# Cross-attention and a ternary-weight GELU feed-forward block over four batches

A Trainium2 kernel in raw Bass, and a series of changes to it. Each change is traced through the code, then its result is given.

For each of four batches the kernel projects the context into `qkT`, forms scores, takes a softmax, applies the result to the layer-normalised input, adds a residual, and then runs a feed-forward block whose weights are quantised to -1, 0 and 1. The sync and scalar engines issue the loads. The tensor engine does the matmuls and transposes into eight PSUM banks, `ps_t[0]` to `ps_t[3]` and `ps_e[0]` to `ps_e[3]`. The scalar engine does the exponentials, GELUs and high fp16 halves, the vector engine the reductions, low halves and residuals, and the gpsimd engine the normalisations and weight rounding. Every bank and many of the buffers are used several times, and the order between engines comes only from hand-counted semaphores such as `qk_ready`, `qkT_done`, `bank_read` and `total_read`.

## The inputs

The reference program's inputs, by name, type and shape:

~~~text
x: float32 [4, 512, 512]
ctx_1024: float32 [4, 512, 256]
L0_xattn_Wq: float32 [128, 256]
L0_xattn_bq: float32 [128]
L0_xattn_Wk: float32 [128, 256]
L0_xattn_bk: float32 [128]
L0_ffn_w1: float32 [2048, 512]
L0_ffn_b1: float32 [2048]
L0_ffn_w2: float32 [512, 2048]
L0_ffn_b2: float32 [512]
~~~

## The kernel

This version passes the check below. Parts that the changes do not touch are left out, as marked.

~~~python
from contextlib import ExitStack
import concourse.bass as bass
from concourse import mybir
from concourse.alu_op_type import AluOpType as ALU
ACT = mybir.ActivationFunctionType
AX = mybir.AxisListType
F32 = mybir.dt.float32
F16 = mybir.dt.float16
U8 = mybir.dt.uint8
I32 = mybir.dt.int32
LN_SCALE = 2.0 ** 10
PROB_SCALE = 2.0 ** 15
HIDDEN_TOP = 2.0 ** 14
LN_EPS = 1e-5
QUANT_EPS = 1e-8
WARM_UP = 10
ROUND = 1.5 * 2.0 ** 23
def xattn_ffn(nc, x, ctx_in, Wq, bq, Wk, bk, w1, b1, w2, b2, out):
    B, L, D = x.shape
    C = ctx_in.shape[2]
    H = Wq.shape[0]
    F = w1.shape[0]
    P = 128
    NT = L // P
    NC = C // P
    ND = D // P
    NF = F // P
    Q = 4
    R = P // Q
    NCH = 8
    WN = F * D // P
    CH = WN // NCH
    GROUPS = NF // 4
    EARLY = 2
    LAST = B - 1
    B1, W1, W2 = 0, 1, 2
    assert ctx_in.shape[1] == L and D == L and H == P and D == ND * P and B == 4
    with ExitStack() as stack:
        def sb(name, shape, dt=F32):
            return stack.enter_context(nc.sbuf_tensor(name, shape, dt))
        def sem(name):
            return stack.enter_context(nc.semaphore(name))
# ... lines 43 to 59 left out
        WT = sb("WT", [P, 2, NC, H])
# ... lines 61 to 92 left out
        ST = 2 * NT * D
# ... lines 94 to 97 left out
        N_TERNARY = 4
        def x2_stage(b):
            return lo_stage[:, 0] if b == 0 else w1_stage[:, b % 2]
        def xn_stage(b):
            return w2_stage[:, 0]
        def probs_stage(b):
            return w2_stage[:, 1]
        def stage_tile(stage, v, t):
            return stage[:, v].rearrange("p (j t m) -> p t j m", j=ND, t=NT)[:, t]
        def x2_stage_tile(b, v, t):
            return x2_stage(b)[:, v].rearrange("p (h j t m) -> p h t j m", h=2, j=ND, t=NT // 2)[:, t // 2, t % 2]
        def by_blocks(tile):
            return tile.rearrange("p (j m) -> p j m", j=ND)
        turned = [w1T[:].rearrange("p k j f -> p (k j f)"), gT_hi[:].rearrange("p k t -> p (k t)"),
                  w2_flat.bitcast(F16)[:, 2 * ST:4 * ST]]
        def turned_half(b, n):
            return turned[min(b, EARLY)][:, n * ST:(n + 1) * ST].rearrange("p (v j t) -> p v j t", v=2, j=ND)
        def xnT(b):
            return turned_half(b, 0)
        def probsT(b):
            return turned_half(b, 1)
        ps_t = [stack.enter_context(nc.psum_tensor(f"ps_t{i}", [P, L], F32)) for i in range(4)]
        ps_e = [stack.enter_context(nc.psum_tensor(f"ps_e{i}", [P, L], F32)) for i in range(4)]
# ... lines 121 to 130 left out
        ident_zero, ident_done = sem("ident_zero"), sem("ident_done")
        rstd_done, xn_done = sem("rstd_done"), sem("xn_done")
        rstd2_done, x2n_done = sem("rstd2_done"), sem("x2n_done")
        scaled, rounded = sem("scaled"), sem("rounded")
        probs_done, b2_added = sem("probs_done"), sem("b2_added")
        WT_ready, b1T_ready, total_ready = sem("WT_ready"), sem("b1T_ready"), sem("total_ready")
        ctx0T_ready = sem("ctx0T_ready")
        qk_ready, scores_ready = sem("qk_ready"), sem("scores_ready")
        xnT_ready, probsT_ready, attn_ready = sem("xnT_ready"), sem("probsT_ready"), sem("attn_ready")
        hidden_ready, y_ready = sem("hidden_ready"), sem("y_ready")
        WT_done, qkT_done, exp_done, abs_done = sem("WT_done"), sem("qkT_done"), sem("exp_done"), sem("abs_done")
        probsT_hi_done, xnT_hi_done = sem("probsT_hi_done"), sem("xnT_hi_done")
        x2_hi_done, xn_hi_done, probs_hi_done = sem("x2_hi_done"), sem("xn_hi_done"), sem("probs_hi_done")
        gelu_done, gT_hi_done = sem("gelu_done"), sem("gT_hi_done")
        zeros_done, ones_done = sem("zeros_done"), sem("ones_done")
        ln_step, ln2_step, minus_half_done = sem("ln_step"), sem("ln2_step"), sem("minus_half_done")
        xn0_read = sem("xn0_read")
        ctx0T_done = sem("ctx0T_done")
        ctxT_ready, b1_col_done, b1_abs_done = sem("ctxT_ready"), sem("b1_col_done"), sem("b1_abs_done")
        stats_done, mv_done = sem("stats_done"), sem("mv_done")
        stats2_done, mv2_done = sem("stats2_done"), sem("mv2_done")
        max_done, inv_done, x2_done, y_done = sem("max_done"), sem("inv_done"), sem("x2_done"), sem("y_done")
        b1_total_read = sem("b1_total_read")
        abs_row_done, total_read, inv_scale_done = sem("abs_row_done"), sem("total_read"), sem("inv_scale_done")
        tern_done = sem("tern_done")
        bound_step, h_scale_done = sem("bound_step"), sem("h_scale_done")
        x2_lo_done, xn_lo_done, probs_lo_done = sem("x2_lo_done"), sem("xn_lo_done"), sem("probs_lo_done")
        bank_read = [sem(f"bank_read{j}") for j in range(4)]
        N_PROBS0, N_XN1, N_PROBS1 = 0, 1, 2
        def n_hidden(b, g):
            return 3 + GROUPS * b + g
        def xn_bank(b, j):
            return ps_e[j] if b == 0 else ps_t[j]
        def qk_bank(b, s):
            if b == 0:
                return ps_t[2 + s]
            return ps_t[s] if b <= EARLY else ps_e[s]
        def scores_bank(b, t):
            return ps_e[t] if b <= EARLY else ps_e[t % 2]
        def chunk_source(m, c):
            if m == 0:
                return w1_flat[:, c * CH:(c + 1) * CH]
            return w2_raw[:, :, 2 * P * c:2 * P * (c + 1)]
        def chunk_whole(m, c):
            src = chunk_source(m, c)
            if m == 0:
                return src.bitcast(F16)[:, 0:CH]
            return src.bitcast(F16)[:, :, 0:2 * P]
        HALVES = (slice(0, D // 2), slice(D // 2, D))
        LAST_BANKS = (ps_e[3], ps_e[0])
        def y_bank(b, t):
            return ps_e[t] if b == 0 else ps_e[2 + t % 2]
        def attn_bank(b, t):
            return ps_e[t] if b < EARLY else ps_e[t % 2]
# ... lines 185 to 187 left out
        w_views = [w1.rearrange("(k p) d -> p k d", p=P), w2.rearrange("(j p) f -> p j f", p=P)]
        b1_view = b1.rearrange("(k c) -> k c", k=NF)
        raws = [w1_raw, w2_raw]
        block = stack.enter_context(nc.Block())
        @block.sync
        def _(sp):
            def load_ctx0():
                rows = ctx_in[0].rearrange("(t p) c -> p t c", p=P)
                for h in range(2):
                    sp.dma_start(ctx0_rows[:, 2 * h:2 * h + 2], rows[:, 2 * h:2 * h + 2]).then_inc(ctx0_here[h], 16)
            def load_ctx(b):
                sp.wait_ge(ctxT_ready, b)
                for q in range(Q):
                    sp.dma_start(ctx_sb[q * R:(q + 1) * R], ctx_view[b, q]).then_inc(ctx_here, 16)
            def load_x(b):
                sp.dma_start(x_sb[:, b], x_tiles[b]).then_inc(x_here[b], 16)
            def load_w(m, h):
                n = raws[m].shape[1] // 4
                for i in (2 * h, 2 * h + 1):
                    sp.dma_start(raws[m][:, i * n:(i + 1) * n, :], w_views[m][:, i * n:(i + 1) * n, :]).then_inc(w_here[m][h], 16)
            def turn(dst, stage, v, here):
                sp.dma_start_transpose(dst[:, v].rearrange("p j (t k) -> p (j t) k", t=NT), stage[:, v]).then_inc(here, 16)
            def turn_x2(b):
                if b >= 2:
                    sp.wait_ge(hidden_ready, NF * (b - 1))
                for v, done in enumerate((x2_hi_done, x2_lo_done)):
                    sp.wait_ge(done, NT * (b + 1))
                    sp.dma_start_transpose(x2T[:, b % 2, v].rearrange("p h j (t k) -> p (h j t) k", k=P),
                                           x2_stage(b)[:, v]).then_inc(x2T_here[b], 16)
            def turn_first_x2(h):
                for v, done in enumerate((x2_hi_done, x2_lo_done)):
                    sp.wait_ge(done, NT // 2 * (h + 1))
                    sp.dma_start_transpose(x2T[:, 0, v, h].rearrange("p j (t k) -> p (j t) k", k=P),
                                           x2_stage(0)[:, v, h * NT * D // 2:(h + 1) * NT * D // 2]).then_inc(x2T_here[0], 16)
            def turn_xn(b):
                if b > EARLY:
                    sp.wait_ge(attn_ready, NT * b)
                sp.wait_ge(xn_hi_done, NT * (b - EARLY + 1))
                turn(xnT(b), xn_stage(b), 0, xnT_here[b - EARLY])
                sp.wait_ge(xn_lo_done, NT * (b - EARLY + 1))
                turn(xnT(b), xn_stage(b), 1, xnT_here[b - EARLY])
            def turn_probs(b):
                sp.wait_ge(probs_hi_done, NT * (b - EARLY + 1))
                turn(probsT(b), probs_stage(b), 0, probsT_here[b - EARLY])
                sp.wait_ge(probs_lo_done, NT * (b - EARLY + 1))
                turn(probsT(b), probs_stage(b), 1, probsT_here[b - EARLY])
            def turn_w1(c):
                sp.wait_ge(tern_done, c + 1)
                sp.dma_start_transpose(w1T[:, 2 * c:2 * c + 2].rearrange("p k j f -> p (k j) f"),
                                       chunk_whole(0, c)).then_inc(w1T_here[c], 16)
            def turn_w2(c):
                if c == 0:
                    for n in range(NCH // 2):
                        sp.wait_ge(w1T_here[n], 16)
                sp.wait_ge(tern_done, NCH + c + 1)
                sp.dma_start_transpose(w2T[:, 2 * c:2 * c + 2].rearrange("p k (j e) -> p (k j) e", j=ND),
                                       w2_ternary[:, c % N_TERNARY]).then_inc(w2T_here[c], 16)
            def store(b, tiles=range(NT)):
                for t in tiles:
                    sp.wait_ge(y_done, NT * b + t + 1)
                    sp.dma_start(out_tiles[b, :, t], x_sb[:, b, t]).then_inc(out_done, 16)
            load_ctx0()
            sp.dma_start(bqk[:, 0:1], bq.rearrange("(p a) -> p a", a=1)).then_inc(bqk_here, 16)
            sp.dma_start(bqk[:, 1:2], bk.rearrange("(p a) -> p a", a=1)).then_inc(bqk_here, 16)
            load_x(0)
            load_ctx(1)
            load_x(1)
            load_w(0, 0)
            load_w(0, 1)
            load_w(1, 0)
            load_w(1, 1)
            load_ctx(2)
            sp.dma_start(b2_sb[:], b2.rearrange("(a d) -> a d", a=1).to_broadcast([P, D])).then_inc(b2_here, 16)
            load_x(2)
            load_x(3)
# ... lines 263 to 287 left out
            def inverse_std(c, ve, r, step, n, done):
                pool.wait_ge(step, 2 * n + 2)
                nc.gpsimd.tensor_tensor(r[:, c], ve[:, c], minus_half[:, c], ALU.pow).then_inc(done, 1)
                pool.wait_ge(done, n + 1)
            def layernorm(b):
                inverse_std(slice(0, NT), var_eps, rstd, ln_step, b, rstd_done)
                if 0 < b <= EARLY:
                    pool.wait_ge(xnT_ready, ND * b)
                elif b > EARLY:
                    pool.wait_ge(xn_hi_done, NT * (b - EARLY))
                    pool.wait_ge(xn_lo_done, NT * (b - EARLY))
                for t in range(NT):
                    nc.gpsimd.tensor_scalar(xn[:, t], x_sb[:, b, t], neg_mean[:, t:t + 1], rstd[:, t:t + 1],
                                            ALU.add, ALU.mult).then_inc(xn_done, 1)
# ... lines 302 to 312 left out
            def normalise_probs(b):
                for t in range(NT):
                    pool.wait_ge(inv_done, NT * b + t + 1)
                    nc.gpsimd.tensor_scalar(probs[:, t], probs[:, t], row_inv[:, t:t + 1], PROB_SCALE,
                                            ALU.mult, ALU.mult).then_inc(probs_done, 1)
            def add_b2(b):
                if b == 0:
                    pool.wait_ge(b2_here, 16)
                for t in range(NT):
                    pool.wait_ge(x2n_done, NT * b + t + 1)
                    nc.gpsimd.tensor_tensor(x_sb[:, b, t], x_sb[:, b, t], b2_sb[:], ALU.add).then_inc(b2_added, 1)
            def round_weights(m):
                pool.wait_ge(inv_scale_done, m + 1)
                for c in range(NCH):
                    src = chunk_source(m, c)
                    nc.gpsimd.tensor_scalar(src, src, inv_scale[:, m:m + 1], ROUND, ALU.mult,
                                            ALU.add).then_inc(scaled, 1)
                    pool.wait_ge(scaled, NCH * m + c + 1)
                    nc.gpsimd.tensor_scalar(chunk_whole(m, c), src, -ROUND, 1.0, ALU.add,
                                            ALU.mult).then_inc(rounded, 1)
# ... lines 333 to 352 left out
            normalise_probs(3)
            add_b2(2)
            layernorm2(3)
            add_b2(3)
        @block.tensor
        def _(pe):
            def first_projection():
                for h in range(2):
                    pe.wait_ge(ctx0_here[h], 16)
                    for k in range(NC):
                        for t in (2 * h, 2 * h + 1):
                            mm = nc.tensor.transpose(ps_t[k][:, t * P:(t + 1) * P], ctx0_columns[:, t, k], ident[:])
                        if h == 1:
                            mm.then_inc(ctx0T_ready, 1)
                pe.wait_ge(WT_done, 1)
                pe.wait_ge(ctx0T_done, 1)
                for s in (1, 0):
                    nc.tensor.matmul(qk_bank(0, s)[:], WT[:, s, 0], ctxT[:, 0], start=True, stop=False)
                pe.wait_ge(ctxT_ready, 1)
                for s in (1, 0):
                    nc.tensor.matmul(qk_bank(0, s)[:], WT[:, s, 1], ctxT[:, 1], start=False,
                                     stop=True).then_inc(qk_ready, 1)
            def project(b, free):
                pe.wait_ge(ctxT_ready, b + 1)
                for s in range(2):
                    free(s)
                    for k in range(NC):
                        mm = nc.tensor.matmul(qk_bank(b, s)[:], WT[:, s, k], ctxT[:, k], start=(k == 0),
                                              stop=(k == NC - 1))
                    mm.then_inc(qk_ready, 1)
            def scores(b, tiles, free):
                pe.wait_ge(qkT_done, 2 * b + 3 if b else 2)
                for t in tiles:
                    free(t)
                    nc.tensor.matmul(scores_bank(b, t)[:], qkT[:, 0, t * P:(t + 1) * P], qkT[:, 1], start=True,
                                     stop=True).then_inc(scores_ready, 1)
            def turn_xn(b):
                pe.wait_ge(xn_done, NT * b + NT)
                for j in range(ND):
                    if b:
                        pe.wait_ge(bank_read[j], N_XN1)
                    else:
                        pe.wait_ge(exp_done, j + 1)
                    for t in range(NT):
                        mm = nc.tensor.transpose(xn_bank(b, j)[:, t * P:(t + 1) * P], xn[:, t, j * P:(j + 1) * P], ident[:])
                    mm.then_inc(xnT_ready, 1)
            def turn_probs(b):
                pe.wait_ge(probs_done, NT * b + NT)
                for j in range(NT):
                    if b:
                        pe.wait_ge(bank_read[j], N_PROBS1)
                    elif j < 2:
                        pe.wait_ge(qkT_done, 3 + j + 1)
                    elif j == 2:
                        pe.wait_ge(b1_col_done, 1)
                    for t in range(NT):
                        mm = nc.tensor.transpose(ps_t[j][:, t * P:(t + 1) * P], probs[:, t, j * P:(j + 1) * P], ident[:])
                    mm.then_inc(probsT_ready, 1)
            def total(m, bank):
                pe.wait_ge(ones_done, 1)
                pe.wait_ge(abs_row_done, m + 1)
                nc.tensor.matmul(bank[:, 0:1], ones[:], abs_row[:, m:m + 1], start=True, stop=True).then_inc(total_ready, 1)
            def attend(b, free, tiles):
                for t in tiles:
                    free(t)
                    for n, (u, v) in enumerate(((0, 0), (1, 0), (0, 1))):
                        for j in range(NT):
                            if t == 0 and b < EARLY:
                                if n == 0 and j == 0:
                                    pe.wait_ge(xnT_hi_done, ND * b + ND)
                                if n == 0:
                                    pe.wait_ge(probsT_hi_done, NT * b + j + 1)
                                if n == 1 and b == 0:
                                    pe.wait_ge(xn0_read, j + 1)
                                if n == 1 and b == 1:
                                    pe.wait_ge(bank_read[j], N_XN1 + 1)
                                if n == 2:
                                    pe.wait_ge(bank_read[j], (N_PROBS1 if b else N_PROBS0) + 1)
                            if t == 0 and b >= EARLY and n == 0 and j == 0:
                                pe.wait_ge(xnT_here[b - EARLY], 32)
                                pe.wait_ge(probsT_here[b - EARLY], 32)
                            mm = nc.tensor.matmul(attn_bank(b, t)[:], xnT(b)[:, u, j, t * P:(t + 1) * P],
                                                  probsT(b)[:, v, j], start=(n == 0 and j == 0),
                                                  stop=(n == 2 and j == NT - 1))
                    mm.then_inc(attn_ready, 1)
            def hidden(b, g):
                if g == 0:
                    pe.wait_ge(x2T_here[b], 32 if b else 64)
                for t in range(4):
                    if b == 0 and t % 2 == 0:
                        pe.wait_ge(w1T_here[2 * g + t // 2], 16)
                    if b == 0 and g == 0 and t == 2:
                        pe.wait_ge(b1_total_read, 1)
                    if b == 0 and g == 0 and t == 3:
                        pe.wait_ge(total_read, W2)
                    pe.wait_ge(bank_read[t], n_hidden(b, g))
                    k = g * 4 + t
                    for v in range(2):
                        for j in range(ND):
                            mm = nc.tensor.matmul(ps_t[t][:], w1T[:, k, j], x2T[:, b % 2, v, :, j],
                                                  start=(v == 0 and j == 0), stop=(v == 1 and j == ND - 1))
                    mm.then_inc(hidden_ready, 1)
            def first_output():
                for k in range(NF):
                    if k % 2 == 0:
                        pe.wait_ge(w2T_here[k // 2], 16)
                    pe.wait_ge(bank_read[k % 4], n_hidden(0, k // 4) + 1)
                    for t in range(NT):
                        if k == 0:
                            pe.wait_ge(exp_done, NT * EARLY + t + 1)
                        for part in (gT_hi, gT_lo):
                            mm = nc.tensor.matmul(y_bank(0, t)[:], part[:, k, t * P:(t + 1) * P], w2T[:, k],
                                                  start=(k == 0 and part is gT_hi), stop=(k == NF - 1 and part is gT_lo))
                        if k == NF - 1:
                            mm.then_inc(y_ready, 1)
            def output(b, t):
                pe.wait_ge(y_done, NT * b + t - 1)
                for k in range(NF):
                    if t == 0:
                        pe.wait_ge(bank_read[k % 4], n_hidden(b, k // 4) + 1)
                    for part in (gT_hi, gT_lo):
                        mm = nc.tensor.matmul(y_bank(b, t)[:], part[:, k, t * P:(t + 1) * P], w2T[:, k],
                                              start=(k == 0 and part is gT_hi), stop=(k == NF - 1 and part is gT_lo))
                mm.then_inc(y_ready, 1)
            def last_output(half, columns):
                for k in range(NF):
                    for part in (gT_hi, gT_lo):
                        mm = nc.tensor.matmul(LAST_BANKS[half][:, columns], part[:, k, (NT - 1) * P:NT * P],
                                              w2T[:, k, columns], start=(k == 0 and part is gT_hi),
                                              stop=(k == NF - 1 and part is gT_lo))
                mm.then_inc(y_ready, 1)
            pe.wait_ge(zeros_done, 1)
            for _ in range(WARM_UP):
                nc.tensor.matmul(ps_e[0][:], gT_lo[:, 0, 0:P], gT_lo[:, 0], start=True, stop=True)
            pe.wait_ge(ident_done, 1)
            pe.wait_ge(W_here, 16 * 2)
            for s in range(2):
                for k in range(NC):
                    mm = nc.tensor.transpose(ps_e[2][:, (2 * s + k) * P:(2 * s + k + 1) * P],
                                             W_columns[:, s, k], ident[:])
            mm.then_inc(WT_ready, 1)
            first_projection()
            def free(t):
                if t == 1:
                    pe.wait_ge(qkT_done, 3)
            scores(0, range(NT), free)
            project(1, lambda k: None)
            pe.wait_ge(b1_here, 16)
            nc.tensor.transpose(ps_t[2][:, 0:NF], b1_rows[:], ident[0:NF, 0:NF]).then_inc(b1T_ready, 1)
            turn_xn(0)
            turn_probs(0)
            scores(1, range(NT), lambda t: pe.wait_ge(xn0_read, t + 1))
            turn_xn(1)
            attend(0, lambda t: pe.wait_ge(exp_done, NT + t + 1), [0, 1])
            turn_probs(1)
            attend(0, lambda t: pe.wait_ge(exp_done, NT + t + 1), [2, 3])
            attend(1, lambda t: pe.wait_ge(x2_done, t + 1), [0])
            pe.wait_ge(bank_read[2], N_PROBS1 + 1)
            total(B1, ps_t[2])
            pe.wait_ge(bank_read[3], N_PROBS1 + 1)
            total(W1, ps_t[3])
            attend(1, lambda t: pe.wait_ge(x2_done, t + 1), [1, 2])
            project(2, lambda s: pe.wait_ge(bank_read[s], N_PROBS1 + 1))
            attend(1, lambda t: pe.wait_ge(x2_done, t + 1), [3])
            pe.wait_ge(total_read, W1)
            total(W2, ps_t[3])
            scores(2, range(NT), lambda t: pe.wait_ge(x2_done, NT + t + 1))
            def scores_free(b):
                def free(t):
                    if t >= 2:
                        pe.wait_ge(exp_done, NT * b + t - 1)
                return free
            def attend_free(b):
                def free(t):
                    if b == EARLY and t < 2:
                        pe.wait_ge(y_done, t + 1)
                    elif t < 2:
                        pe.wait_ge(exp_done, NT * b + t + 3)
                    else:
                        pe.wait_ge(x2_done, NT * b + t - 1)
                return free
            for g in range(GROUPS):
# ... lines 535 to 560 left out
            for half, columns in enumerate(HALVES):
                if half == 0:
                    pe.wait_ge(y_done, NT * LAST + 2)
                else:
                    pe.wait_ge(x2_done, NT * B)
                last_output(half, columns)
        @block.scalar
        def _(act):
            def copy_first_qk():
                for s, columns, n in ((1, slice(0, L), 1), (0, slice(0, P), 2), (0, slice(P, L), 2)):
                    act.wait_ge(qk_ready, n)
                    nc.scalar.activation(qkT[:, s, columns], qk_bank(0, s)[:, columns], ACT.Identity,
                                         bias=bqk[:, s:s + 1]).then_inc(qkT_done, 1)
            def copy_qk(b):
                for s in range(2):
                    act.wait_ge(qk_ready, 2 * b + s + 1)
                    nc.scalar.activation(qkT[:, s], qk_bank(b, s)[:], ACT.Identity,
                                         bias=bqk[:, s:s + 1]).then_inc(qkT_done, 1)
            def exps(b, tiles=range(NT)):
                for t in tiles:
                    act.wait_ge(max_done, NT * b + t + 1)
                    nc.scalar.activation(probs[:, t], scores_bank(b, t)[:], ACT.Exp, bias=row_max[:, t:t + 1],
                                         accum_out=row_sum[:, t:t + 1]).then_inc(exp_done, 1)
            def high_turned_probs(b):
                for j in range(NT):
                    act.wait_ge(probsT_ready, NT * b + j + 1)
                    nc.scalar.copy(probsT(b)[:, 0, j], ps_t[j][:]).then_inc(probsT_hi_done, 1)
            def high_turned_xn(b):
                for j in range(ND):
                    act.wait_ge(xnT_ready, ND * b + j + 1)
                    nc.scalar.copy(xnT(b)[:, 0, j], xn_bank(b, j)[:]).then_inc(xnT_hi_done, 1)
            def high_x2(b, tiles=range(NT)):
# ... lines 593 to 603 left out
            def high_xn(b):
                if b == EARLY:
                    act.wait_ge(tern_done, 2 * NCH)
                else:
                    act.wait_ge(xnT_here[0], 32)
                    act.wait_ge(probsT_here[0], 32)
                for t in range(NT):
                    act.wait_ge(xn_done, NT * b + t + 1)
                    nc.scalar.copy(stage_tile(xn_stage(b), 0, t), by_blocks(xn[:, t])).then_inc(xn_hi_done, 1)
            def high_probs(b):
                for t in range(NT):
                    act.wait_ge(probs_done, NT * b + t + 1)
                    nc.scalar.copy(stage_tile(probs_stage(b), 0, t), by_blocks(probs[:, t])).then_inc(probs_hi_done, 1)
            def sum_abs(m, chunks):
                flat = raws[m][:].rearrange("p a b -> p (a b)")
                for c in chunks:
                    if c % (NCH // 2) == 0:
                        act.wait_ge(w_here[m][c // (NCH // 2)], 16 * 2)
                    if m or c:
                        act.wait_ge(abs_done, NCH * m + c)
                    nc.scalar.activation(abs_out[:], flat[:, c * CH:(c + 1) * CH], ACT.Abs,
                                         accum_out=abs_sum[:, m, c:c + 1]).then_inc(abs_done, 1)
            def gelus(b, g):
                for pair in range(2):
                    for t in (2 * pair, 2 * pair + 1):
                        k = 4 * g + t
                        act.wait_ge(hidden_ready, NF * b + k + 1)
                        nc.scalar.activation(ps_t[t][:], ps_t[t][:], ACT.Gelu, scale=1.0 / LN_SCALE,
                                             bias=b1_col[:, k:k + 1]).then_inc(gelu_done, 1)
                    for t in (2 * pair, 2 * pair + 1):
                        k = 4 * g + t
                        act.wait_ge(gelu_done, NF * b + k + 1)
                        nc.scalar.activation(gT_hi[:, k], ps_t[t][:], ACT.Identity,
                                             scale=h_scale[:, 0:1]).then_inc(gT_hi_done, 1)
            act.dma_start(W_raw[:, 0, :], Wq).then_inc(W_here, 16)
            act.dma_start(W_raw[:, 1, :], Wk).then_inc(W_here, 16)
            act.dma_start(b1_rows[:], b1_view).then_inc(b1_here, 16)
            act.wait_ge(WT_ready, 1)
            nc.scalar.copy(WT[:].rearrange("p s k h -> p (s k h)"), ps_e[2][:]).then_inc(WT_done, 1)
            act.wait_ge(bqk_here, 16 * 2)
            copy_first_qk()
            exps(0)
            copy_qk(1)
            high_turned_xn(0)
            high_turned_probs(0)
            sum_abs(0, (0, 1))
            exps(1)
# ... lines 651 to 660 left out
            exps(2)
            act.wait_ge(h_scale_done, 1)
            for g in range(GROUPS):
                gelus(0, g)
# ... lines 665 to 676 left out
                gelus(2, g)
            high_x2(3)
            for g in range(GROUPS):
                gelus(3, g)
        @block.vector
        def _(dve):
            def copy_turned_ctx0():
                for k, done in enumerate((ctx0T_done, ctxT_ready)):
                    dve.wait_ge(ctx0T_ready, k + 1)
                    nc.vector.tensor_copy(ctxT[:, k], ps_t[k][:]).then_inc(done, 1)
            def turn_ctx(b):
                dve.wait_ge(ctx_here, 16 * Q * b)
                dve.wait_ge(qk_ready, 2 * b)
                nc.vector.transpose(ctxT[:].rearrange("p k (tb r) -> p tb k r", r=R),
                                    ctx_sb[:].rearrange("p tb (c k) -> p tb k c", c=R)).then_inc(ctxT_ready, 1)
            def low_turned_probs(b, tiles=range(NT)):
                for j in tiles:
                    dve.wait_ge(probsT_hi_done, NT * b + j + 1)
                    nc.vector.tensor_tensor(probsT(b)[:, 1, j], ps_t[j][:], probsT(b)[:, 0, j],
                                            ALU.subtract).then_inc(bank_read[j], 1)
            def low_turned_xn(b):
                for j in range(ND):
                    dve.wait_ge(xnT_hi_done, ND * b + j + 1)
                    nc.vector.tensor_tensor(xnT(b)[:, 1, j], xn_bank(b, j)[:], xnT(b)[:, 0, j],
                                            ALU.subtract).then_inc(bank_read[j] if b else xn0_read, 1)
            def low_x2(b, tiles=range(NT)):
                if b == 3:
                    dve.wait_ge(x2T_here[1], 32)
                for t in tiles:
                    dve.wait_ge(x2_hi_done, NT * b + t + 1)
                    nc.vector.tensor_tensor(x2_stage_tile(b, 1, t), by_blocks(x2n[:, t]),
                                            x2_stage_tile(b, 0, t), ALU.subtract).then_inc(x2_lo_done, 1)
            def low_xn(b):
                if b > EARLY:
                    dve.wait_ge(xnT_here[0], 32)
                    dve.wait_ge(probsT_here[0], 32)
                for t in range(NT):
                    dve.wait_ge(xn_hi_done, NT * (b - EARLY) + t + 1)
                    nc.vector.tensor_tensor(stage_tile(xn_stage(b), 1, t), by_blocks(xn[:, t]),
                                            stage_tile(xn_stage(b), 0, t), ALU.subtract).then_inc(xn_lo_done, 1)
            def low_probs(b):
                for t in range(NT):
                    dve.wait_ge(probs_hi_done, NT * (b - EARLY) + t + 1)
                    nc.vector.tensor_tensor(stage_tile(probs_stage(b), 1, t), by_blocks(probs[:, t]),
                                            stage_tile(probs_stage(b), 0, t), ALU.subtract).then_inc(probs_lo_done, 1)
            def maximum(b, t):
                dve.wait_ge(scores_ready, NT * b + t + 1)
                nc.vector.tensor_reduce(row_max[:, t:t + 1], scores_bank(b, t)[:], AX.X, ALU.max,
                                        negate=True).then_inc(max_done, 1)
            def inverse(b, t):
                dve.wait_ge(exp_done, NT * b + t + 1)
                nc.vector.reciprocal(row_inv[:, t:t + 1], row_sum[:, t:t + 1]).then_inc(inv_done, 1)
            def scaled_moments(c, mv_t, ve, nm, step):
                nc.vector.tensor_scalar(ve[:, c], mv_t[:, c, 1], LN_EPS, LN_SCALE ** -2, ALU.add, ALU.mult).then_inc(step, 1)
                nc.vector.tensor_scalar(nm[:, c], mv_t[:, c, 0], -1.0, None, ALU.mult).then_inc(step, 1)
            def moments(b):
                dve.wait_ge(x_here[b], 16)
                for t in range(NT):
                    nc.vector.bn_stats(stats[:, t], x_sb[:, b, t]).then_inc(stats_done, 1)
                for t in range(NT):
                    dve.wait_ge(stats_done, NT * b + t + 1)
                    nc.vector.bn_aggr(mv[:, t], stats[:, t]).then_inc(mv_done, 1)
                if b:
                    dve.wait_ge(xn_done, NT * b)
                dve.wait_ge(mv_done, NT * (b + 1))
                scaled_moments(slice(0, NT), mv, var_eps, neg_mean, ln_step)
            def residual(b, t):
                dve.wait_ge(attn_ready, NT * b + t + 1)
                nc.vector.scalar_tensor_tensor(out=x_sb[:, b, t], in0=attn_bank(b, t)[:],
                                               scalar=1.0 / (LN_SCALE * PROB_SCALE), in1=x_sb[:, b, t],
                                               op0=ALU.mult, op1=ALU.add).then_inc(x2_done, 1)
            def moments2(b, t):
                dve.wait_ge(x2_done, NT * b + t + 1)
                nc.vector.bn_stats(stats2[:, t], x_sb[:, b, t]).then_inc(stats2_done, 1)
            def aggregate2(b, tiles=range(NT)):
                for t in tiles:
                    dve.wait_ge(stats2_done, NT * b + t + 1)
                    nc.vector.bn_aggr(mv2[:, t], stats2[:, t]).then_inc(mv2_done, 1)
                c = slice(tiles[0], tiles[-1] + 1)
                if b:
                    dve.wait_ge(x2n_done, NT * b)
                dve.wait_ge(mv2_done, NT * b + c.stop)
                scaled_moments(c, mv2, var_eps2, neg_mean2, ln2_step)
            def abs_rows(m):
                dve.wait_ge(abs_done, NCH * m)
                nc.vector.tensor_reduce(abs_row[:, m:m + 1], abs_sum[:, m - 1], AX.X, ALU.add).then_inc(abs_row_done, 1)
            def quantiser_scale(m, bank):
                dve.wait_ge(total_ready, m + 1)
                nc.vector.tensor_scalar(scale[:, m - 1:m], bank[:, 0:1], 1.0 / (F * D), QUANT_EPS,
                                        ALU.mult, ALU.max).then_inc(total_read, 1)
                dve.wait_ge(total_read, m)
                nc.vector.reciprocal(inv_scale[:, m - 1:m], scale[:, m - 1:m]).then_inc(inv_scale_done, 1)
            def b1_columns():
                dve.wait_ge(b1T_ready, 1)
                nc.vector.tensor_copy(b1_col[:], ps_t[2][:, 0:NF]).then_inc(b1_col_done, 1)
                nc.vector.memset(ones[:], 1.0).then_inc(ones_done, 1)
                dve.wait_ge(b1_col_done, 1)
                nc.vector.tensor_scalar(b1_abs[:].bitcast(I32), b1_col[:].bitcast(I32), 0x7FFFFFFF, None,
                                        ALU.bitwise_and).then_inc(b1_abs_done, 1)
                dve.wait_ge(b1_abs_done, 1)
                nc.vector.tensor_reduce(abs_row[:, B1:B1 + 1], b1_abs[:], AX.X, ALU.add).then_inc(abs_row_done, 1)
            def scale_gelu():
                dve.wait_ge(total_ready, B1 + 1)
                nc.vector.tensor_scalar(bound[:], ps_t[2][:, 0:1], float(D + 1), None, ALU.add).then_inc(b1_total_read, 1)
                dve.wait_ge(b1_total_read, 1)
                nc.vector.tensor_scalar(bound[:].bitcast(I32), bound[:].bitcast(I32), 0x7F800000, None,
                                        ALU.bitwise_and).then_inc(bound_step, 1)
                dve.wait_ge(bound_step, 1)
                nc.vector.tensor_scalar(h_unscale[:], bound[:], 1.0 / HIDDEN_TOP, None, ALU.mult).then_inc(bound_step, 1)
                dve.wait_ge(bound_step, 2)
                nc.vector.reciprocal(h_scale[:], h_unscale[:]).then_inc(h_scale_done, 1)
            def quantise(m, c):
                n = NCH * m + c
                dve.wait_ge(rounded, n + 1)
                whole = chunk_whole(m, c)
                if m == 0:
                    out_t, in_t = whole, whole
                else:
                    if c == 0:
                        for i in range(NCH // 2, NCH):
                            dve.wait_ge(w1T_here[i], 16)
                    if c >= N_TERNARY:
                        dve.wait_ge(w2T_here[c - N_TERNARY], 16)
                    out_t = w2_ternary[:, c % N_TERNARY].rearrange("p (k j f) -> p k j f", k=2, j=ND)
                    in_t = whole.rearrange("p j (k f) -> p k j f", k=2)
                nc.vector.tensor_scalar(out_t, in_t, -1.0, 1.0, ALU.max, ALU.min).then_inc(tern_done, 1)
            def low_gelus(b, tiles):
                for k in tiles:
                    t = k % 4
                    dve.wait_ge(gT_hi_done, NF * b + k + 1)
                    nc.vector.scalar_tensor_tensor(out=gT_lo[:, k], in0=ps_t[t][:], scalar=h_scale[:, 0:1],
                                                   in1=gT_hi[:, k], op0=ALU.mult, op1=ALU.subtract).then_inc(bank_read[t], 1)
            def result(b, t):
                dve.wait_ge(y_ready, NT * b + t + 1)
                dve.wait_ge(b2_added, NT * b + t + 1)
                nc.vector.scalar_tensor_tensor(out=x_sb[:, b, t], in0=y_bank(b, t)[:],
                                               scalar=h_unscale[:, 0:1], in1=x_sb[:, b, t],
                                               op0=ALU.mult, op1=ALU.add).then_inc(y_done, 1)
            nc.vector.memset(gT_lo[:, 0], 0.0).then_inc(zeros_done, 1)
            nc.vector.memset(minus_half[:], -0.5).then_inc(minus_half_done, 1)
            copy_turned_ctx0()
            moments(0)
            turn_ctx(1)
            maximum(0, 0)
            maximum(0, 1)
            maximum(0, 2)
            inverse(0, 0)
            maximum(0, 3)
            for t in range(1, NT):
                inverse(0, t)
            b1_columns()
            moments(1)
            low_turned_xn(0)
            low_turned_probs(0)
            maximum(1, 0)
            maximum(1, 1)
            maximum(1, 2)
# ... lines 834 to 840 left out
            residual(0, 1)
            moments2(0, 1)
            aggregate2(0, (0, 1))
            low_turned_probs(1)
            residual(0, 2)
            moments2(0, 2)
            residual(0, 3)
            moments2(0, 3)
            aggregate2(0, (2, 3))
            abs_rows(W1)
            low_x2(0, (0, 1))
            quantiser_scale(W1, ps_t[3])
            turn_ctx(2)
            residual(1, 0)
            low_x2(0, (2, 3))
            quantise(0, 0)
            scale_gelu()
            residual(1, 1)
            quantise(0, 1)
            residual(1, 2)
            quantise(0, 2)
            abs_rows(W2)
            residual(1, 3)
# ... lines 864 to 959 left out
_INS = ["x", "ctx_1024", "L0_xattn_Wq", "L0_xattn_bq", "L0_xattn_Wk", "L0_xattn_bk",
        "L0_ffn_w1", "L0_ffn_b1", "L0_ffn_w2", "L0_ffn_b2"]
def kernel(**inputs):
# ... lines 963 to 967 left out
    for name in _INS:
        a = np.ascontiguousarray(inputs[name])
        arrays[f"in_{name}"] = a
        args.append(nc.dram_tensor(f"in_{name}", a.shape, mybir.dt.from_np(a.dtype), kind="ExternalInput").ap())
    shape = arrays["in_x"].shape
    out = nc.dram_tensor("out", shape, F32, kind="ExternalOutput").ap()
# ... lines 974 to 977 left out
~~~

## The check

Each version is built for the chip and then run in the instruction-level simulator with its race detector on. The run must end, and the outputs must be finite and agree with the reference within bounds. A version can fail by a data race (a PSUM bank conflict among them), a semaphore race, a deadlock, NaN or inf, wrong values, a read of memory that it has not written, or a refusal by the build. The simulator fills memory that was never written with NaN and refuses most reads of bytes that still belong to an earlier tile.

## Change 1, to the kernel above

~~~diff
--- before.py
+++ after.py
@@ -247,8 +247,6 @@
                     sp.wait_ge(y_done, NT * b + t + 1)
                     sp.dma_start(out_tiles[b, :, t], x_sb[:, b, t]).then_inc(out_done, 16)
             load_ctx0()
-            sp.dma_start(bqk[:, 0:1], bq.rearrange("(p a) -> p a", a=1)).then_inc(bqk_here, 16)
-            sp.dma_start(bqk[:, 1:2], bk.rearrange("(p a) -> p a", a=1)).then_inc(bqk_here, 16)
             load_x(0)
             load_ctx(1)
             load_x(1)
@@ -637,6 +635,8 @@
                                              scale=h_scale[:, 0:1]).then_inc(gT_hi_done, 1)
             act.dma_start(W_raw[:, 0, :], Wq).then_inc(W_here, 16)
             act.dma_start(W_raw[:, 1, :], Wk).then_inc(W_here, 16)
+            act.dma_start(bqk[:, 0:1], bq.rearrange("(p a) -> p a", a=1)).then_inc(bqk_here, 16)
+            act.dma_start(bqk[:, 1:2], bk.rearrange("(p a) -> p a", a=1)).then_inc(bqk_here, 16)
             act.dma_start(b1_rows[:], b1_view).then_inc(b1_here, 16)
             act.wait_ge(WT_ready, 1)
             nc.scalar.copy(WT[:].rearrange("p s k h -> p (s k h)"), ps_e[2][:]).then_inc(WT_done, 1)
~~~

The change moves the two loads of `bqk` from the sync engine's queue to the scalar engine's queue, ahead of the `b1_rows` load, and leaves every wait as it was. Two things are to be checked: whether `bqk_here` reaches its full count only once both columns of `bqk` have landed, and whether the scalar engine issues both loads before any wait that depends on them.

Each moved line ends in `.then_inc(bqk_here, 16)`, and the sync engine's copies are deleted, so the two loads supply 16 + 16 = 32. The reader's line is `act.wait_ge(bqk_here, 16 * 2)`. The Trainium skill, on its page "DMA: Bandwidth & Descriptors", says that only a DMA's full 16 means that all its data has landed. Neither load supplies more than 16, so 32 needs both columns complete, whichever finishes first. They write different columns and need no order between them.

The scalar engine's program opens with five `act.dma_start` lines: two into `W_raw`, two into `bqk`, one into `b1_rows`. Its first wait, `act.wait_ge(WT_ready, 1)`, stands after all five. The tensor engine raises `WT_ready` behind `pe.wait_ge(W_here, 16 * 2)`, and those loads are issued ahead of the moved ones. The wait on `bqk_here` stands just before `copy_first_qk()`, and `copy_qk(1)` follows on the same engine. Both loads are issued before any wait that needs them.

Verdict: it passes the check.

Result: the version passed the check.

## Change 2, to the kernel above

This one passes the check and is taken as given; later changes start from it.

~~~diff
--- before.py
+++ after.py
@@ -14,6 +14,7 @@
 LN_EPS = 1e-5
 QUANT_EPS = 1e-8
 WARM_UP = 10
+WARM_UP_2 = 4
 ROUND = 1.5 * 2.0 ** 23
 def xattn_ffn(nc, x, ctx_in, Wq, bq, Wk, bk, w1, b1, w2, b2, out):
     B, L, D = x.shape
@@ -150,7 +151,6 @@
         stats_done, mv_done = sem("stats_done"), sem("mv_done")
         stats2_done, mv2_done = sem("stats2_done"), sem("mv2_done")
         max_done, inv_done, x2_done, y_done = sem("max_done"), sem("inv_done"), sem("x2_done"), sem("y_done")
-        b1_total_read = sem("b1_total_read")
         abs_row_done, total_read, inv_scale_done = sem("abs_row_done"), sem("total_read"), sem("inv_scale_done")
         tern_done = sem("tern_done")
         bound_step, h_scale_done = sem("bound_step"), sem("h_scale_done")
@@ -403,8 +403,8 @@
                         pe.wait_ge(bank_read[j], N_PROBS1)
                     elif j < 2:
                         pe.wait_ge(qkT_done, 3 + j + 1)
-                    elif j == 2:
-                        pe.wait_ge(b1_col_done, 1)
+                    elif j == 3:
+                        pe.wait_ge(total_read, B1 + 1)
                     for t in range(NT):
                         mm = nc.tensor.transpose(ps_t[j][:, t * P:(t + 1) * P], probs[:, t, j * P:(j + 1) * P], ident[:])
                     mm.then_inc(probsT_ready, 1)
@@ -441,10 +441,8 @@
                 for t in range(4):
                     if b == 0 and t % 2 == 0:
                         pe.wait_ge(w1T_here[2 * g + t // 2], 16)
-                    if b == 0 and g == 0 and t == 2:
-                        pe.wait_ge(b1_total_read, 1)
                     if b == 0 and g == 0 and t == 3:
-                        pe.wait_ge(total_read, W2)
+                        pe.wait_ge(total_read, W2 + 1)
                     pe.wait_ge(bank_read[t], n_hidden(b, g))
                     k = g * 4 + t
                     for v in range(2):
@@ -492,13 +490,16 @@
                                              W_columns[:, s, k], ident[:])
             mm.then_inc(WT_ready, 1)
             first_projection()
+            pe.wait_ge(b1_here, 16)
+            nc.tensor.transpose(ps_e[3][:, 0:NF], b1_rows[:], ident[0:NF, 0:NF]).then_inc(b1T_ready, 1)
             def free(t):
                 if t == 1:
                     pe.wait_ge(qkT_done, 3)
+                elif t == 3:
+                    pe.wait_ge(b1_col_done, 1)
             scores(0, range(NT), free)
+            total(B1, ps_t[3])
             project(1, lambda k: None)
-            pe.wait_ge(b1_here, 16)
-            nc.tensor.transpose(ps_t[2][:, 0:NF], b1_rows[:], ident[0:NF, 0:NF]).then_inc(b1T_ready, 1)
             turn_xn(0)
             turn_probs(0)
             scores(1, range(NT), lambda t: pe.wait_ge(xn0_read, t + 1))
@@ -506,15 +507,12 @@
             attend(0, lambda t: pe.wait_ge(exp_done, NT + t + 1), [0, 1])
             turn_probs(1)
             attend(0, lambda t: pe.wait_ge(exp_done, NT + t + 1), [2, 3])
-            attend(1, lambda t: pe.wait_ge(x2_done, t + 1), [0])
-            pe.wait_ge(bank_read[2], N_PROBS1 + 1)
-            total(B1, ps_t[2])
             pe.wait_ge(bank_read[3], N_PROBS1 + 1)
             total(W1, ps_t[3])
-            attend(1, lambda t: pe.wait_ge(x2_done, t + 1), [1, 2])
+            attend(1, lambda t: pe.wait_ge(x2_done, t + 1), range(3))
             project(2, lambda s: pe.wait_ge(bank_read[s], N_PROBS1 + 1))
             attend(1, lambda t: pe.wait_ge(x2_done, t + 1), [3])
-            pe.wait_ge(total_read, W1)
+            pe.wait_ge(total_read, W1 + 1)
             total(W2, ps_t[3])
             scores(2, range(NT), lambda t: pe.wait_ge(x2_done, NT + t + 1))
             def scores_free(b):
@@ -764,11 +762,11 @@
                 dve.wait_ge(total_ready, m + 1)
                 nc.vector.tensor_scalar(scale[:, m - 1:m], bank[:, 0:1], 1.0 / (F * D), QUANT_EPS,
                                         ALU.mult, ALU.max).then_inc(total_read, 1)
-                dve.wait_ge(total_read, m)
+                dve.wait_ge(total_read, m + 1)
                 nc.vector.reciprocal(inv_scale[:, m - 1:m], scale[:, m - 1:m]).then_inc(inv_scale_done, 1)
             def b1_columns():
                 dve.wait_ge(b1T_ready, 1)
-                nc.vector.tensor_copy(b1_col[:], ps_t[2][:, 0:NF]).then_inc(b1_col_done, 1)
+                nc.vector.tensor_copy(b1_col[:], ps_e[3][:, 0:NF]).then_inc(b1_col_done, 1)
                 nc.vector.memset(ones[:], 1.0).then_inc(ones_done, 1)
                 dve.wait_ge(b1_col_done, 1)
                 nc.vector.tensor_scalar(b1_abs[:].bitcast(I32), b1_col[:].bitcast(I32), 0x7FFFFFFF, None,
@@ -777,8 +775,8 @@
                 nc.vector.tensor_reduce(abs_row[:, B1:B1 + 1], b1_abs[:], AX.X, ALU.add).then_inc(abs_row_done, 1)
             def scale_gelu():
                 dve.wait_ge(total_ready, B1 + 1)
-                nc.vector.tensor_scalar(bound[:], ps_t[2][:, 0:1], float(D + 1), None, ALU.add).then_inc(b1_total_read, 1)
-                dve.wait_ge(b1_total_read, 1)
+                nc.vector.tensor_scalar(bound[:], ps_t[3][:, 0:1], float(D + 1), None, ALU.add).then_inc(total_read, 1)
+                dve.wait_ge(total_read, B1 + 1)
                 nc.vector.tensor_scalar(bound[:].bitcast(I32), bound[:].bitcast(I32), 0x7F800000, None,
                                         ALU.bitwise_and).then_inc(bound_step, 1)
                 dve.wait_ge(bound_step, 1)
@@ -815,8 +813,10 @@
             nc.vector.memset(gT_lo[:, 0], 0.0).then_inc(zeros_done, 1)
             nc.vector.memset(minus_half[:], -0.5).then_inc(minus_half_done, 1)
             copy_turned_ctx0()
+            b1_columns()
             moments(0)
             turn_ctx(1)
+            scale_gelu()
             maximum(0, 0)
             maximum(0, 1)
             maximum(0, 2)
@@ -824,7 +824,6 @@
             maximum(0, 3)
             for t in range(1, NT):
                 inverse(0, t)
-            b1_columns()
             moments(1)
             low_turned_xn(0)
             low_turned_probs(0)
@@ -844,17 +843,16 @@
             low_turned_probs(1)
             residual(0, 2)
             moments2(0, 2)
+            abs_rows(W1)
             residual(0, 3)
             moments2(0, 3)
             aggregate2(0, (2, 3))
-            abs_rows(W1)
+            quantiser_scale(W1, ps_t[3])
             low_x2(0, (0, 1))
-            quantiser_scale(W1, ps_t[3])
             turn_ctx(2)
             residual(1, 0)
             low_x2(0, (2, 3))
             quantise(0, 0)
-            scale_gelu()
             residual(1, 1)
             quantise(0, 1)
             residual(1, 2)
~~~

## Change 3, on top of change 2

~~~diff
--- before.py
+++ after.py
@@ -14,7 +14,6 @@
 LN_EPS = 1e-5
 QUANT_EPS = 1e-8
 WARM_UP = 10
-WARM_UP_2 = 4
 ROUND = 1.5 * 2.0 ** 23
 def xattn_ffn(nc, x, ctx_in, Wq, bq, Wk, bk, w1, b1, w2, b2, out):
     B, L, D = x.shape
@@ -162,9 +161,7 @@
         def xn_bank(b, j):
             return ps_e[j] if b == 0 else ps_t[j]
         def qk_bank(b, s):
-            if b == 0:
-                return ps_t[2 + s]
-            return ps_t[s] if b <= EARLY else ps_e[s]
+            return ps_t[s] if b in (1, EARLY) else ps_e[s]
         def scores_bank(b, t):
             return ps_e[t] if b <= EARLY else ps_e[t % 2]
         def chunk_source(m, c):
~~~

The change removes an unused constant and moves the first batch's projections from `ps_t[2]` and `ps_t[3]` to `ps_e[0]` and `ps_e[1]`. Two things are to be checked: whether the first projection's accumulation groups start afresh in `ps_e[0]` after the warm-up matmuls, and whether every read of `ps_e[0]` by `copy_first_qk` ends before `scores(0, ...)` writes its first tile there.

The ten warm-up matmuls write `ps_e[0]`, each with `start=True`. `first_projection` then writes `qk_bank(0, 0)`, now the same bank, with `start=True` for `WT[:, s, 0]` and `start=False` for `WT[:, s, 1]`. Matmuls complete in program order, the starting one overwrites all 512 columns, and the other group lies in `ps_e[1]`. The projection starts afresh.

`copy_first_qk` makes three copies. The first reads `ps_e[1]` and takes `qkT_done` to 1. The second reads columns 0 to 127 of `ps_e[0]` and takes it to 2. The third reads columns 128 to 511 of `ps_e[0]` and takes it to 3. `scores(0, ...)` passes its wait at 2, and `free(t)` asks for 3 only at `if t == 1:`.

Tile 0 goes to `scores_bank(0, 0)`, which is `ps_e[0]`, so its matmul can write while the third copy still reads. The Trainium skill's page "PSUM — Partial Sum Buffer" states that hardware does not arbitrate two engines in one bank and quadrant. The write races the read.

Verdict: it fails with a data race.

Result: the version failed with a data race.

~~~text
PsumBankConflict: PSUM bank conflict (core 0): PE WRITE(ps_e0) and the earlier Activation READ(ps_e0) both use PSUM bank 4, partitions 0-31, and nothing orders them: the earlier instruction is Activation instruction #7 and engine PE is only synchronized with Activation instructions through #6. Two engines may not access one 2048-byte PSUM bank within the same 32-partition quadrant at the same time, reads included and whether or not their bytes overlap (here partitions 0-127 on Activation and 0-127 on PE): the bank is one single-ported RAM per partition and the hardware does not arbitrate. On trn2 the NEFF runs to completion and NRT reports TRAINIUM_NC_ERROR_TYPE_PSUM_COLLISION (NRT_EXEC_COMPLETED_WITH_ERR, code 1004), a colliding read can return corrupted data and a colliding Activation or DVE write is mostly dropped; measured for every pairing of a PE write, an Activation read or write and a DVE read or write in one block, clean across quadrants and across banks. Order the two with a semaphore wait, or put them on different banks. (neuron-cc's scheduler fences such pairs, in a pass concourse does not run; Tile serializes the accesses to each PSUM bank.)
[cut]
~~~

## Change 4, on top of change 2

~~~diff
--- before.py
+++ after.py
@@ -246,10 +246,10 @@
                 for t in tiles:
                     sp.wait_ge(y_done, NT * b + t + 1)
                     sp.dma_start(out_tiles[b, :, t], x_sb[:, b, t]).then_inc(out_done, 16)
-            load_ctx0()
+            load_ctx(0)
+            load_x(0)
             sp.dma_start(bqk[:, 0:1], bq.rearrange("(p a) -> p a", a=1)).then_inc(bqk_here, 16)
             sp.dma_start(bqk[:, 1:2], bk.rearrange("(p a) -> p a", a=1)).then_inc(bqk_here, 16)
-            load_x(0)
             load_ctx(1)
             load_x(1)
             load_w(0, 0)
@@ -356,22 +356,9 @@
             add_b2(3)
         @block.tensor
         def _(pe):
-            def first_projection():
-                for h in range(2):
-                    pe.wait_ge(ctx0_here[h], 16)
-                    for k in range(NC):
-                        for t in (2 * h, 2 * h + 1):
-                            mm = nc.tensor.transpose(ps_t[k][:, t * P:(t + 1) * P], ctx0_columns[:, t, k], ident[:])
-                        if h == 1:
-                            mm.then_inc(ctx0T_ready, 1)
-                pe.wait_ge(WT_done, 1)
-                pe.wait_ge(ctx0T_done, 1)
-                for s in (1, 0):
-                    nc.tensor.matmul(qk_bank(0, s)[:], WT[:, s, 0], ctxT[:, 0], start=True, stop=False)
-                pe.wait_ge(ctxT_ready, 1)
-                for s in (1, 0):
-                    nc.tensor.matmul(qk_bank(0, s)[:], WT[:, s, 1], ctxT[:, 1], start=False,
-                                     stop=True).then_inc(qk_ready, 1)
+            def warm_up(times):
+                for _ in range(times):
+                    nc.tensor.matmul(ps_e[0][:], gT_lo[:, 0, 0:P], gT_lo[:, 0], start=True, stop=True)
             def project(b, free):
                 pe.wait_ge(ctxT_ready, b + 1)
                 for s in range(2):
@@ -480,8 +467,7 @@
                                               stop=(k == NF - 1 and part is gT_lo))
                 mm.then_inc(y_ready, 1)
             pe.wait_ge(zeros_done, 1)
-            for _ in range(WARM_UP):
-                nc.tensor.matmul(ps_e[0][:], gT_lo[:, 0, 0:P], gT_lo[:, 0], start=True, stop=True)
+            warm_up(WARM_UP)
             pe.wait_ge(ident_done, 1)
             pe.wait_ge(W_here, 16 * 2)
             for s in range(2):
@@ -489,16 +475,16 @@
                     mm = nc.tensor.transpose(ps_e[2][:, (2 * s + k) * P:(2 * s + k + 1) * P],
                                              W_columns[:, s, k], ident[:])
             mm.then_inc(WT_ready, 1)
-            first_projection()
             pe.wait_ge(b1_here, 16)
             nc.tensor.transpose(ps_e[3][:, 0:NF], b1_rows[:], ident[0:NF, 0:NF]).then_inc(b1T_ready, 1)
+            warm_up(WARM_UP_2)
+            pe.wait_ge(WT_done, 1)
+            project(0, lambda s: None)
+            total(B1, ps_t[3])
             def free(t):
-                if t == 1:
-                    pe.wait_ge(qkT_done, 3)
-                elif t == 3:
+                if t == 3:
                     pe.wait_ge(b1_col_done, 1)
             scores(0, range(NT), free)
-            total(B1, ps_t[3])
             project(1, lambda k: None)
             turn_xn(0)
             turn_probs(0)
@@ -678,13 +664,10 @@
                 gelus(3, g)
         @block.vector
         def _(dve):
-            def copy_turned_ctx0():
-                for k, done in enumerate((ctx0T_done, ctxT_ready)):
-                    dve.wait_ge(ctx0T_ready, k + 1)
-                    nc.vector.tensor_copy(ctxT[:, k], ps_t[k][:]).then_inc(done, 1)
             def turn_ctx(b):
-                dve.wait_ge(ctx_here, 16 * Q * b)
-                dve.wait_ge(qk_ready, 2 * b)
+                dve.wait_ge(ctx_here, 16 * Q * (b + 1))
+                if b:
+                    dve.wait_ge(qk_ready, 2 * b)
                 nc.vector.transpose(ctxT[:].rearrange("p k (tb r) -> p tb k r", r=R),
                                     ctx_sb[:].rearrange("p tb (c k) -> p tb k c", c=R)).then_inc(ctxT_ready, 1)
             def low_turned_probs(b, tiles=range(NT)):
@@ -812,7 +795,7 @@
                                                op0=ALU.mult, op1=ALU.add).then_inc(y_done, 1)
             nc.vector.memset(gT_lo[:, 0], 0.0).then_inc(zeros_done, 1)
             nc.vector.memset(minus_half[:], -0.5).then_inc(minus_half_done, 1)
-            copy_turned_ctx0()
+            turn_ctx(0)
             b1_columns()
             moments(0)
             turn_ctx(1)
~~~

The change replaces `first_projection` with `load_ctx(0)`, `turn_ctx(0)` and `project(0, ...)`, adds a second warm-up, puts `total(B1, ps_t[3])` before `scores(0, ...)`, and drops the `qkT_done` wait at tile 1 of that step. Two things are to be checked: whether `copy_first_qk` reads `ps_t[3]` after its projection finishes and before the total overwrites it, and whether `qkT[:, 0]` is complete where `scores(0, ...)` reads it.

`copy_first_qk` begins with `(1, slice(0, L), 1)`: it waits for `qk_ready` at 1 and reads `qk_bank(0, 1)`, which is `ps_t[3]`. `project(0, ...)` runs `for s in range(2)`, so count 1 comes from s = 0, in `ps_t[2]`. Until then the tensor engine has written `ps_e[0]`, `ps_e[2]`, `ps_e[3]` and `ps_t[2]`. Its matmuls into `ps_t[3]` follow, and the copy does not wait for them: once `bqk` has landed, it can read while that bank is still unwritten. The far side is open too, since `total(B1, ps_t[3])` waits for `ones_done` and `abs_row_done`, not for `qkT_done`.

`qkT_done` at 2 stands for `qkT[:, 1]` and columns 0 to 127 of `qkT[:, 0]`; columns 128 to 511 bring 3. `scores(0, ...)` passes at 2, and `free` no longer asks for 3 before tile 1 reads columns 128 to 255. That is a further fault.

The total and the scores come after the s = 1 matmuls on the tensor queue, while the copy is released before them. The unwritten read of `ps_t[3]` is met first.

Verdict: it reads memory that it has not written, or goes out of bounds.

Result: the version read memory that it had not written, or went out of bounds.

~~~text
RuntimeError: Attempt to read data for psum tensor ps_t3 (id: 4) accessed memory that's uninitialized
~~~
